# A change to a kernel

A Trainium2 kernel in Tile for eight cores. Each change is traced through the code before it is run; then its result is given, and at the end why.

## The reference

~~~python
import numpy as np
import jax
import jax.numpy as jnp
def _softmax(x, axis=-1):
    return jax.nn.softmax(x, axis=axis)
def _gelu(x):
    return jax.nn.gelu(x, approximate=True)
def _silu(x):
    return jax.nn.silu(x)
def _sigmoid(x):
    return jax.nn.sigmoid(x)
def _layernorm(x, axis=-1, eps=1e-05):
    m = jnp.mean(x, axis=axis, keepdims=True)
    v = jnp.var(x, axis=axis, keepdims=True)
    return (x - m) / jnp.sqrt(v + eps)
def _scatter_add(tgt, idx, src, axis=0):
    return tgt.at[idx].add(src)
def _segment_sum(src, seg, n):
    return jax.ops.segment_sum(src, seg, n)
kernel_name = 'mk_xattn_ffn_d1_seqx_r4_d457e2'
def setup_float32(seed: int=0):
    np.random.seed(seed)
    _w = jnp.asarray
    def _rec_inputs():
        import jax
        import jax.numpy as jnp
        _rk = jax.random.key(0)
        x = 7.22e-05 + 1 * jax.random.normal(jax.random.fold_in(_rk, 1), (4, 512, 512), jnp.float32)
        _lenS = 512 - jax.random.randint(jax.random.fold_in(_rk, 7), (4,), 0, max(1, 512 // 4) + 1, jnp.int32)
        _lenS2 = 512 - jax.random.randint(jax.random.fold_in(_rk, 8), (4,), 0, max(1, 512 // 4) + 1, jnp.int32)
        _ctx_1024P = jax.random.normal(jax.random.fold_in(_rk, 11), (4, 16, 256), jnp.float32)
        _ctx_1024c = jax.random.dirichlet(jax.random.fold_in(_rk, 511), 0.3 * jnp.ones((16,), jnp.float32), (4, 512))
        _ctx_1024t = jnp.einsum('bsk,bkd->bsd', _ctx_1024c, _ctx_1024P)
        _ctx_1024t = _ctx_1024t * jax.lax.rsqrt(jnp.mean(jnp.square(_ctx_1024t)) + 1e-12) * 0.953939
        ctx_1024 = 2.81802e-05 + 1.00001 * (_ctx_1024t + 0.3 * jax.random.normal(jax.random.fold_in(_rk, 611), (4, 512, 256), jnp.float32))
        return (x, ctx_1024)
    x, ctx_1024 = _rec_inputs()
    def _L0_xattn_setup():
        import jax, jax.numpy as jnp
        import numpy as np
        key = jax.random.key(0)
        ks = jax.random.split(key, 6)
        B, L, N, C, D = (8, 128, 512, 256, 128)
        return {'teacher_logits': jax.random.normal(ks[0], (B, L, N), dtype=jnp.float32), 'teacher_features': jax.random.normal(ks[1], (B, N, C), dtype=jnp.float32), 'Wq': jax.random.normal(ks[2], (D, C), dtype=jnp.float32) * (1.0 / np.sqrt(C)), 'bq': jnp.zeros((D,), dtype=jnp.float32), 'Wk': jax.random.normal(ks[3], (D, C), dtype=jnp.float32) * (1.0 / np.sqrt(C)), 'bk': jnp.zeros((D,), dtype=jnp.float32)}
    _L0_xattn_all = _L0_xattn_setup()
    _L0_xattn_in = {k: v for k, v in _L0_xattn_all.items() if k in ('Wq', 'bq', 'Wk', 'bk')}
    del _L0_xattn_all
    def _L0_ffn_setup():
        import jax, jax.numpy as jnp
        import numpy as np
        B, S, H = (2, 256, 512)
        E, K = (8, 2)
        I = 352
        IS = 1408
        WSCALE = 0.02
        key = jax.random.key(0)
        ks = jax.random.split(key, 9)
        f32 = jnp.float32
        return {'hidden_states': jax.random.normal(ks[0], (B, S, H), dtype=f32), 'gate_w': jax.random.normal(ks[1], (E, H), dtype=f32) * WSCALE, 'w_gate': jax.random.normal(ks[2], (E, H, I), dtype=f32) * WSCALE, 'w_up': jax.random.normal(ks[3], (E, H, I), dtype=f32) * WSCALE, 'w_down': jax.random.normal(ks[4], (E, I, H), dtype=f32) * WSCALE, 'sw_gate': jax.random.normal(ks[5], (H, IS), dtype=f32) * WSCALE, 'sw_up': jax.random.normal(ks[6], (H, IS), dtype=f32) * WSCALE, 'sw_down': jax.random.normal(ks[7], (IS, H), dtype=f32) * WSCALE, 'shared_gate_w': jax.random.normal(ks[8], (H, 1), dtype=f32) * WSCALE}
    _L0_ffn_all = _L0_ffn_setup()
    _L0_ffn_in = {k: v for k, v in _L0_ffn_all.items() if k in ('gate_w', 'w_gate', 'w_up', 'w_down', 'sw_gate', 'sw_up', 'sw_down', 'shared_gate_w')}
    del _L0_ffn_all
    return {'x': x, 'ctx_1024': ctx_1024, 'L0_xattn_Wq': _L0_xattn_in['Wq'], 'L0_xattn_bq': _L0_xattn_in['bq'], 'L0_xattn_Wk': _L0_xattn_in['Wk'], 'L0_xattn_bk': _L0_xattn_in['bk'], 'L0_ffn_gate_w': _L0_ffn_in['gate_w'], 'L0_ffn_w_gate': _L0_ffn_in['w_gate'], 'L0_ffn_w_up': _L0_ffn_in['w_up'], 'L0_ffn_w_down': _L0_ffn_in['w_down'], 'L0_ffn_sw_gate': _L0_ffn_in['sw_gate'], 'L0_ffn_sw_up': _L0_ffn_in['sw_up'], 'L0_ffn_sw_down': _L0_ffn_in['sw_down'], 'L0_ffn_shared_gate_w': _L0_ffn_in['shared_gate_w']}
def reference_float32(x, ctx_1024, L0_xattn_Wq, L0_xattn_bq, L0_xattn_Wk, L0_xattn_bk, L0_ffn_gate_w, L0_ffn_w_gate, L0_ffn_w_up, L0_ffn_w_down, L0_ffn_sw_gate, L0_ffn_sw_up, L0_ffn_sw_down, L0_ffn_shared_gate_w):
    import jax
    import jax.numpy as jnp
    def _L0_xattn_ref(teacher_logits, teacher_features, Wq, bq, Wk, bk):
        import jax, jax.numpy as jnp
        import numpy as np
        query = jnp.einsum('bnc,dc->bnd', teacher_features, Wq) + bq
        key = jnp.einsum('bnc,dc->bnd', teacher_features, Wk) + bk
        energy = jnp.einsum('bnd,bmd->bnm', query, key)
        attention = jax.nn.softmax(energy, axis=-1)
        x_m = jnp.einsum('bln,bmn->blm', teacher_logits, attention)
        return x_m
    def _L0_ffn_ref(hidden_states, gate_w, w_gate, w_up, w_down, sw_gate, sw_up, sw_down, shared_gate_w):
        import jax, jax.numpy as jnp
        import numpy as np
        B, S, H = (2, 256, 512)
        E, K = (8, 2)
        I = 352
        IS = 1408
        WSCALE = 0.02
        x = hidden_states
        logits = jnp.einsum('bsh,eh->bse', x, gate_w)
        probs = jax.nn.softmax(logits, axis=-1)
        top_w, top_i = jax.lax.top_k(probs, K)
        top_w = top_w / jnp.sum(top_w, axis=-1, keepdims=True)
        onehot = jax.nn.one_hot(top_i, E, dtype=x.dtype)
        combine = jnp.einsum('bsk,bske->bse', top_w, onehot)
        g = jnp.einsum('bsh,ehi->besi', x, w_gate)
        u = jnp.einsum('bsh,ehi->besi', x, w_up)
        h = jax.nn.silu(g) * u
        expert_out = jnp.einsum('besi,eih->besh', h, w_down)
        moe_out = jnp.einsum('besh,bse->bsh', expert_out, combine)
        sh = jax.nn.silu(x @ sw_gate) * (x @ sw_up)
        shared_out = sh @ sw_down
        shared_gate = jax.nn.sigmoid(x @ shared_gate_w)
        return moe_out + shared_out * shared_gate
    x = x + _L0_xattn_ref(_layernorm(x, axis=-1), ctx_1024, L0_xattn_Wq, L0_xattn_bq, L0_xattn_Wk, L0_xattn_bk)
    x = x + _L0_ffn_ref(_layernorm(x, axis=-1), L0_ffn_gate_w, L0_ffn_w_gate, L0_ffn_w_up, L0_ffn_w_down, L0_ffn_sw_gate, L0_ffn_sw_up, L0_ffn_sw_down, L0_ffn_shared_gate_w)
    return x
_drawn_inputs = setup_float32
def setup_float32(seed=0):
    import zlib
    import numpy as np
    out = dict(_drawn_inputs(seed))
    spreads = {'L0_xattn_bq': (0.0, 0.1), 'L0_xattn_bk': (0.0, 0.8)}
    factors = {'L0_ffn_gate_w': 2.869, 'L0_ffn_shared_gate_w': 7.884}
    for name, (base, spread) in spreads.items():
        noise = np.random.default_rng([zlib.crc32(name.encode()), seed]).standard_normal(out[name].shape)
        drawn = base * np.exp(spread * noise) if base else spread * noise
        out[name] = jnp.asarray(drawn.astype(out[name].dtype))
    for name, factor in factors.items():
        out[name] = (out[name] * factor).astype(out[name].dtype)
    return out
def setup_inputs():
    return {k: jnp.asarray(v).astype(jnp.bfloat16) for k, v in setup_float32(0).items()}
def reference(**inputs):
    out = reference_float32(**{k: v.astype(jnp.float32) for k, v in inputs.items()})
    return jax.tree.map(lambda v: v.astype(jnp.bfloat16), out)
~~~

## The kernel

This version passes the check below.

~~~python
import concourse.bass as bass
import concourse.tile as tile
from concourse import mybir
from concourse.masks import make_identity, make_upper_triangular
from concourse.libnrt import PhysicalAddress
from concourse.replica_groups import get_dma_mask_from_physical, logical_to_physical_core_id
BF = mybir.dt.bfloat16
F32 = mybir.dt.float32
I32 = mybir.dt.int32
ACT = mybir.ActivationFunctionType
ALU = mybir.AluOpType
AX = mybir.AxisListType
ET = mybir.EngineType
CAP = 52
def input_shard_spec():
    ab = ("core_a", "core_b")
    return {
        "x": (ab, "hbm", None),
        "ctx_1024": (ab, None, None),
    }
def kernel(tc, ins, outs):
    nc = tc.nc
    E, I, H, IS, L = 8, 352, 512, 1408, 256
    C = CAP
    x, ctx = ins["x"], ins["ctx_1024"]
    out = outs[0]
    ICH = [(0, 128), (128, 128), (256, 96)]
    with (
        tc.sbuf_pool(name="const", bufs=1) as cp,
        tc.sbuf_pool(name="wts", bufs=1) as wp,
        tc.sbuf_pool(name="work", bufs=2) as kp,
        tc.psum_pool(name="ps", bufs=2) as ps,
        tc.psum_pool(name="psb", bufs=4) as psb,
        tc.psum_pool(name="pso", bufs=1) as pso,
    ):
        ctx_sb = cp.tile([128, 4, 256], BF, name="ctx_sb")
        wqk = cp.tile([128, 2, 256], BF, name="wqk")
        x_sb = cp.tile([128, 2, H], BF, name="x_sb")
        bqk = cp.tile([128, 2], BF, name="bqk")
        gw_sb = cp.tile([9, H], BF, name="gw_sb")
        swg = wp.tile([128, 4, IS], BF, name="swg")
        swu = wp.tile([128, 4, IS], BF, name="swu")
        swd = wp.tile([128, 11, H], BF, name="swd")
        wg = wp.tile([128, E, 4, I], BF, name="wg")
        wu = wp.tile([128, E, 4, I], BF, name="wu")
        wd = wp.tile([128, E, 3, H], BF, name="wd")
        ident = cp.tile([128, 128], BF, name="ident")
        tri = cp.tile([128, 128], BF, name="tri")
        iota = cp.tile([128, E, 64], BF, name="iota")
        ones = cp.tile([128, 1], BF, name="ones")
        bqk_f = cp.tile([128, 2], F32, name="bqk_f")
        nhalf = cp.tile([128, 2], F32, name="nhalf")
        phalf = cp.tile([128, 2], F32, name="phalf")
        scr = cp.tile([128, 1], F32, name="scr")
        wz = cp.tile([128, 128], BF, name="wz")
        ctxT = cp.tile([128, 2, 512], BF, name="ctxT")
        wT = cp.tile([128, 4, 128], BF, name="wT")
        kT = cp.tile([128, 512], BF, name="kT")
        qT = cp.tile([128, 512], BF, name="qT")
        xT = [cp.tile([128, 4, 128], BF, name=f"xT{t}") for t in range(2)]
        dgx = [[cp.tile([128, 128], BF, name=f"dgx{t}{i}") for i in range(2)] for t in range(2)]
        aT = [cp.tile([128, 4, 128], BF, name=f"aT{j}") for j in range(4)]
        x2 = [cp.tile([128, H], F32, name=f"x2_{t}") for t in range(2)]
        x2n = [cp.tile([128, H], BF, name=f"x2n{t}") for t in range(2)]
        x2T = cp.tile([128, 4, L], BF, name="x2T")
        gwT = cp.tile([128, 4, 9], BF, name="gwT")
        selh = [cp.tile([128, 9], BF, name=f"selh{t}") for t in range(2)]
        comb = [cp.tile([128, 9, 1], F32, name=f"comb{t}") for t in range(2)]
        cov = [cp.tile([128, E], BF, name=f"cov{t}") for t in range(2)]
        flag = cp.tile([1, 1 + E], I32, name="flag")
        P = [cp.tile([128, E, 64], BF, name=f"P{t}") for t in range(2)]
        Pw = [cp.tile([128, 4, 2, 64], BF, name=f"Pw{t}") for t in range(2)]
        PT = [cp.tile([128, 4, 128], BF, name=f"PT{t}") for t in range(2)]
        xg = [cp.tile([128, E * 2 * C], BF, name=f"xg{k}") for k in range(4)]
        hT = cp.tile([128, E, 3, 2, 64], BF, name="hT")
        Y = [[cp.tile([128, H], BF, name=f"Y{t}_{q}") for q in range(4)] for t in range(2)]
        hs = [cp.tile([128, L], BF, name=f"hs{c}") for c in range(11)]
        u = [cp.tile([128, H], F32, name=f"u{t}") for t in range(2)]
        pieces = [(0, 0, 256), (0, 256, H), (1, 0, 256), (1, 256, H)]
        y = [cp.tile([128, c1 - c0], BF, name=f"y{i}") for i, (t, c0, c1) in enumerate(pieces)]
        recv = [cp.tile([128, 7, c1 - c0], BF, name=f"recv{i}") for i, (t, c0, c1) in enumerate(pieces)]
        def tps(srcs, rows=128, pool=None, name="p_b"):
            if pool is None:
                pt = ps.tile([128, len(srcs), 128], BF, name="pt", tag="tp")
            else:
                pt = pool.tile([128, len(srcs), 128], BF, name=name)
            for i, s in enumerate(srcs):
                nc.tensor.transpose(pt[:, i, :rows], s, ident[:rows, :rows])
            return pt[:, :, :rows]
        def warm(n, pool):
            w = ps.tile([128, 128], F32, name="pt", tag="tp") if pool is ps else pool.tile([128, 128], F32, name="acc0")
            for _ in range(n):
                nc.tensor.matmul(w[:], wz[:], wz[:], start=True, stop=True)
        with tc.manual_schedule(engines={ET.PE, ET.DVE, ET.Activation, ET.Pool, ET.SP}):
            nc.sync.dma_start(out=ctx_sb[:], in_=ctx[0].rearrange("(j p) c -> p j c", p=128))
            nc.sync.dma_start(out=wqk[:, 0, :], in_=ins["L0_xattn_Wq"][:, :])
            nc.sync.dma_start(out=wqk[:, 1, :], in_=ins["L0_xattn_Wk"][:, :])
            nc.sync.dma_start(out=x_sb[:], in_=x[0].rearrange("(t p) h -> p t h", p=128))
            nc.sync.dma_start(out=bqk[:, 0:1], in_=ins["L0_xattn_bq"].rearrange("(p o) -> p o", o=1))
            nc.sync.dma_start(out=bqk[:, 1:2], in_=ins["L0_xattn_bk"].rearrange("(p o) -> p o", o=1))
            nc.sync.dma_start(out=gw_sb[0:8, :], in_=ins["L0_ffn_gate_w"][:, :])
            nc.sync.dma_start(out=gw_sb[8:9, :], in_=ins["L0_ffn_shared_gate_w"].rearrange("h o -> o h"))
            sg_v = ins["L0_ffn_sw_gate"].rearrange("(k p) i -> p k i", p=128)
            su_v = ins["L0_ffn_sw_up"].rearrange("(k p) i -> p k i", p=128)
            for c0, c1 in ((0, 640), (640, IS)):
                nc.sync.dma_start(out=swg[:, :, c0:c1], in_=sg_v[:, :, c0:c1])
                nc.sync.dma_start(out=swu[:, :, c0:c1], in_=su_v[:, :, c0:c1])
            for e in range(E):
                nc.sync.dma_start(out=wg[:, e], in_=ins["L0_ffn_w_gate"][e].rearrange("(k p) i -> p k i", p=128))
                nc.sync.dma_start(out=wu[:, e], in_=ins["L0_ffn_w_up"][e].rearrange("(k p) i -> p k i", p=128))
                nc.sync.dma_start(out=wd[:, e, 0:2, :], in_=ins["L0_ffn_w_down"][e, 0:256].rearrange("(k p) h -> p k h", p=128))
                nc.sync.dma_start(out=wd[0:96, e, 2, :], in_=ins["L0_ffn_w_down"][e, 256:352])
            nc.sync.dma_start(out=swd[:], in_=ins["L0_ffn_sw_down"].rearrange("(k p) h -> p k h", p=128))
            nc.vector.memset(wz[:], 0.0)
            make_identity(nc, ident[:])
            nc.gpsimd.memset(nhalf[:], -0.5)
            nc.vector.memset(phalf[:], 0.5)
            nc.vector.memset(scr[:], 0.0)
            nc.vector.memset(ones[:], 1.0)
            for t in range(2):
                nc.vector.memset(selh[t][:, 8:9], 0.5)
            nc.scalar.activation(scr[:], scr[:], ACT.Exp)
            make_upper_triangular(nc, tri[:], val=2.0, diag=False)
            nc.gpsimd.iota(iota[:], pattern=[[0, E], [1, 64]], base=-256, channel_multiplier=0,
                           allow_small_or_imprecise_dtypes=True)
            nc.gpsimd.memset(iota[:, :, C:64], 1024.0)
            nc.gpsimd.memset(hT[:], 0.0)
            warm(22, pso)
            def ctx_t(h):
                return tps([ctx_sb[:, j, c * 128:(c + 1) * 128] for c in range(2) for j in (2 * h, 2 * h + 1)])
            def ctx_out(h, copy, p):
                copy(ctxT[:, :, h * 256:h * 256 + 256].rearrange("p c (j q) -> p c j q", j=2), p.rearrange("p (c j) q -> p c j q", c=2))
            def w_t(w):
                p = tps([wqk[:, w, c * 128:(c + 1) * 128] for c in range(2)], pool=psb)
                nc.vector.tensor_copy(wT[:, 2 * w:2 * w + 2, :], p)
            ctx_out(0, nc.scalar.copy, ctx_t(0))
            w_t(1)
            ctx_out(1, nc.vector.tensor_copy, ctx_t(1))
            w_t(0)
            sm = kp.tile([128, 2], F32, name="sm")
            sqo = kp.tile([128, 512], BF, name="sqo")
            nc.scalar.activation(sqo[:], x_sb[:, 0, :], ACT.Identity, accum_out=sm[:, 0:1])
            nc.scalar.activation(sqo[:], x_sb[:, 0, :], ACT.Square, accum_out=sm[:, 1:2])
            nc.vector.tensor_copy(bqk_f[:], bqk[:])
            pk = psb.tile([128, 512], F32, name="p_b")
            pq0 = psb.tile([128, 512], F32, name="p_b")
            pq = psb.tile([128, 512], F32, name="p_b")
            for h in range(2):
                hsl = slice(h * 256, h * 256 + 256)
                for c in range(2):
                    nc.tensor.matmul(pk[:, hsl], wT[:, 2 + c, :], ctxT[:, c, hsl], start=(c == 0), stop=(c == 1))
            for p, lo, hi in ((pq0, 0, 128), (pq, 128, 512)):
                for c in range(2):
                    nc.tensor.matmul(p[:, lo:hi], wT[:, c, :], ctxT[:, c, lo:hi], start=(c == 0), stop=(c == 1))
            nc.scalar.activation(kT[:], pk[:], ACT.Identity, bias=bqk_f[:, 1:2])
            mv1 = [kp.tile([128, 2], F32, name=f"mva{t}") for t in range(2)]
            ve1 = kp.tile([128, 2], F32, name="ve1")
            sd1 = kp.tile([128, 2], F32, name="sd1")
            rs1 = kp.tile([128, 2], F32, name="rs1")
            sdh = kp.tile([128, 2], BF, name="sdh")
            sdl = kp.tile([128, 2], F32, name="sdl")
            nm1 = kp.tile([128, 2], F32, name="nm1")
            sta = kp.tile([128, 6], F32, name="sta")
            nc.vector.tensor_scalar_mul(nm1[:, 0:1], sm[:, 0:1], -1.0 / H)
            nc.vector.tensor_scalar_mul(mv1[0][:, 0:1], sm[:, 0:1], 1.0 / H)
            nc.vector.tensor_scalar(mv1[0][:, 1:2], sm[:, 1:2], 1.0 / H, 1e-5, ALU.mult, ALU.add)
            nc.vector.tensor_scalar_add(qT[:, 0:128], pq0[:, 0:128], bqk_f[:, 0:1])
            nc.vector.scalar_tensor_tensor(ve1[:, 0:1], mv1[0][:, 0:1], nm1[:, 0:1], mv1[0][:, 1:2], ALU.mult, ALU.add)
            nc.vector.bn_stats(sta[:], x_sb[:, 1, :])
            def std1(t):
                ts = slice(t, t + 1)
                nc.gpsimd.tensor_tensor(sd1[:, ts], ve1[:, ts], phalf[:, 0:1], ALU.pow)
                nc.gpsimd.tensor_copy(sdh[:, ts], sd1[:, ts])
                nc.gpsimd.tensor_sub(sdl[:, ts], sd1[:, ts], sdh[:, ts])
                nc.gpsimd.tensor_scalar_mul(dgx[t][0][:], ident[:], sd1[:, ts])
                nc.gpsimd.tensor_scalar_mul(dgx[t][1][:], ident[:], sdl[:, ts])
            std1(0)
            pxT = [tps([x_sb[:, t, k * 128:(k + 1) * 128] for k in range(4)], pool=(None, pso)[t], name="acc1") for t in range(2)]
            nc.scalar.activation(qT[:, 128:512], pq[:, 128:512], ACT.Identity, bias=bqk_f[:, 0:1])
            nc.scalar.copy(xT[0][:], pxT[0])
            sc = []
            for j in range(4):
                p = psb.tile([128, 512], F32, name="p_b")
                nc.tensor.matmul(p[:], qT[:, j * 128:(j + 1) * 128], kT[:], start=True, stop=True)
                sc.append(p)
            pg = tps([gw_sb[:, k * 128:(k + 1) * 128] for k in range(4)], rows=9)
            ex = [kp.tile([128, 512], BF, name=f"ex{j}") for j in range(4)]
            zs = [kp.tile([128, 1], F32, name=f"z{j}") for j in range(4)]
            dgs = [kp.tile([128, 128], BF, name=f"dg{j}") for j in range(4)]
            nms = [kp.tile([128, 1], F32, name=f"nm{j}") for j in range(4)]
            def rowmax(j):
                nc.vector.reduce_max(nms[j][:], sc[j][:], axis=AX.X, negate=True)
                nc.scalar.activation(ex[j][:], sc[j][:], ACT.Exp, bias=nms[j][:], accum_out=zs[j][:])
            rz = [kp.tile([128, 1], F32, name=f"rz{j}") for j in range(4)]
            def recip(j):
                nc.vector.reciprocal(rz[j][:], zs[j][:])
            def diag(j):
                nc.vector.tensor_scalar_mul(dgs[j][:], ident[:], rz[j][:])
            pa = [None] * 4
            def a_t(j):
                if j == 3:
                    pa[3] = [pa3a, pa3b]
                    ph = pa[3]
                else:
                    pa[j] = ps.tile([128, 4, 128], F32, name="pt", tag="tp") if j else pa0
                    ph = [pa[j][:, 0:2, :], pa[j][:, 2:4, :]]
                for k in range(4):
                    nc.tensor.matmul(ph[k // 2][:, k % 2, :], ex[j][:, k * 128:(k + 1) * 128], dgs[j][:], start=True, stop=True)
            pa0 = psb.tile([128, 4, 128], F32, name="p_b")
            pa3a = psb.tile([128, 2, 128], F32, name="p_b")
            at01 = psb.tile([128, 2, 128], F32, name="p_b")
            pa3b = psb.tile([128, 2, 128], F32, name="p_b")
            at = [[None, None], [None, None]]
            def fl(t, h):
                return at[t][h][:].rearrange("p j q -> p (j q)")
            def at_x(t, h, pool):
                at[t][h] = at01 if (t, h) == (0, 1) else pool.tile([128, 2, 128], F32, name=f"acc{t}" if pool is pso else "p_b")
                for i in range(2):
                    nc.tensor.matmul(fl(t, h), dgx[t][i][:], x_sb[:, t, h * 256:h * 256 + 256], start=(i == 0), stop=False)
            def attn(j, t):
                for k in range(4):
                    nc.tensor.matmul(at[t][j // 2][:, j % 2, :], xT[t][:, k, :], aT[j][:, k, :], start=False, stop=(j % 2 == 1 and k == 3))
            sts = [kp.tile([128, 2, 6], F32, name=f"stb{t}") for t in range(2)]
            mvb = kp.tile([128, 2, 2], F32, name="mvb")
            ve5 = kp.tile([128, 2], F32, name="ve5")
            veb = kp.tile([128, 2], F32, name="veb")
            rsb = kp.tile([128, 2], F32, name="rsb")
            nmr = kp.tile([128, 2], F32, name="nmr")
            def x2_stats(t, h):
                nc.vector.bn_stats(sts[t][:, h, :], fl(t, h))
            def x2_copy(t, h):
                nc.scalar.activation(x2[t][:, h * 256:h * 256 + 256], fl(t, h), ACT.Identity,
                                     bias=nm1[:, t:t + 1], scale=rs1[:, t:t + 1])
            def x2_rstd(t):
                nc.vector.bn_aggr(mvb[:, t, :], sts[t][:])
                nc.gpsimd.tensor_tensor(veb[:, t:t + 1], mvb[:, t, 1:2], ve5[:, t:t + 1], ALU.add)
                nc.gpsimd.tensor_tensor(rsb[:, t:t + 1], veb[:, t:t + 1], nhalf[:, 0:1], ALU.pow)
            rowmax(0)
            nc.vector.bn_aggr(mv1[1][:], sta[:])
            rowmax(1)
            nc.vector.tensor_scalar_add(ve1[:, 1:2], mv1[1][:, 1:2], 1e-5)
            rowmax(2)
            std1(1)
            nc.gpsimd.tensor_tensor(rs1[:], ve1[:], nhalf[:], ALU.pow)
            rowmax(3)
            recip(0)
            recip(1)
            at_x(0, 0, pso)
            at_x(0, 1, psb)
            nc.vector.tensor_copy(gwT[:], pg)
            diag(0)
            a_t(0)
            diag(1)
            a_t(1)
            recip(2)
            diag(2)
            a_t(2)
            recip(3)
            nc.scalar.copy(aT[0][:], pa[0][:])
            diag(3)
            a_t(3)
            attn(0, 0)
            nc.vector.tensor_copy(aT[1][:], pa[1][:])
            nc.scalar.copy(aT[2][:], pa[2][:])
            nc.vector.tensor_copy(aT[3][:, 2:4, :], pa[3][1][:])
            nc.scalar.copy(aT[3][:, 0:2, :], pa[3][0][:])
            nc.scalar.activation(scr[:], scr[:], ACT.Silu)
            nc.vector.tensor_copy(xT[1][:], pxT[1])
            for j in range(1, 4):
                attn(j, 0)
            at_x(1, 0, pso)
            at_x(1, 1, psb)
            for j in range(4):
                attn(j, 1)
            x2c = [kp.tile([128, H], BF, name=f"x2c{t}") for t in range(2)]
            dg2 = [kp.tile([128, 128], BF, name=f"dgr{t}") for t in range(2)]
            def x2_scale(t):
                nc.vector.tensor_scalar_mul(dg2[t][:], ident[:], rsb[:, t:t + 1])
            def x2_neg(t):
                nc.vector.tensor_scalar_mul(nmr[:, t:t + 1], mvb[:, t, 0:1], -1.0)
            def x2_cent(t, h):
                nc.scalar.activation(x2c[t][:, h * 256:h * 256 + 256], fl(t, h), ACT.Identity, bias=nmr[:, t:t + 1])
            x2_stats(0, 0)
            nc.vector.tensor_scalar_mul(ve5[:], ve1[:], 1e-5)
            x2_stats(0, 1)
            x2_rstd(0)
            x2_neg(0)
            for t in range(2):
                nc.vector.scalar_tensor_tensor(nm1[:, t:t + 1], mv1[t][:, 0:1], -1.0, rs1[:, t:t + 1], ALU.mult, ALU.mult)
            x2_cent(0, 0)
            x2_cent(0, 1)
            x2_copy(0, 1)
            x2_stats(1, 0)
            x2_scale(0)
            x2_stats(1, 1)
            x2_rstd(1)
            x2_neg(1)
            warm(4, ps)
            def gu_sh(c, p, t0, t1):
                for w, W in enumerate((swg, swu)):
                    for k in range(4):
                        nc.tensor.matmul(p[:, w, t0:t1], W[:, k, c * 128:(c + 1) * 128], x2T[:, k, t0:t1],
                                         start=(k == 0), stop=(k == 3))
            def act_sh(c, p):
                s = kp.tile([128, L], BF, name="s_g", bufs=4)
                nc.scalar.activation(s[:], p[:, 0, :], ACT.Silu)
                nc.vector.tensor_mul(hs[c][:], s[:], p[:, 1, :])
            thp, m8s = [], []
            def router_a(t):
                p = ps.tile([128, 9], F32, name="pt", tag="tp")
                for k in range(4):
                    nc.tensor.matmul(p[:], x2T[:, k, t * 128:(t + 1) * 128], gwT[:, k, :], start=(k == 0), stop=(k == 3))
                m8 = kp.tile([128, 8], F32, name=f"m8{t}")
                nc.vector.max(m8[:], p[:, 0:8])
                nc.vector.tensor_scalar(selh[t][:, 0:8], p[:, 0:8], m8[:, 1:2], 0.5, ALU.is_ge, ALU.mult)
                nb = kp.tile([128, 1], F32, name=f"nb{t}")
                nc.vector.tensor_scalar(nb[:], m8[:, 0:1], m8[:, 1:2], -0.5, ALU.add, ALU.mult)
                th = kp.tile([128, 9], F32, name=f"th{t}")
                nc.scalar.activation(th[:, 0:8], p[:, 0:8], ACT.Tanh, bias=nb[:])
                nc.scalar.activation(th[:, 8:9], p[:, 8:9], ACT.Tanh, scale=0.5)
                thp.append(th)
            def router_b(t):
                pos = ps.tile([128, E], F32, name="pt", tag="tp")
                nc.tensor.matmul(pos[:], tri[:], selh[t][:, 0:8], start=True, stop=True)
                pm = kp.tile([128, E, 1], BF, name=f"pm{t}")
                nc.vector.scalar_tensor_tensor(pm[:, :, 0], selh[t][:, 0:8], -512.0, pos[:], ALU.mult, ALU.add)
                nc.vector.tensor_tensor(P[t][:], iota[:], pm[:].broadcast_to([128, E, 64]), ALU.is_equal)
                nc.vector.scalar_tensor_tensor(comb[t][:, :, 0], thp[t][:], 1.0, selh[t][:], ALU.add, ALU.mult)
                nc.vector.scalar_tensor_tensor(cov[t][:], pos[:], C - 0.5, comb[t][:, 0:8, 0], ALU.is_ge, ALU.mult)
            pc = [psb.tile([128, 2, L], F32, name="p_b") for _ in range(3)]
            def x2_t(t):
                for h in range(2):
                    p = ps.tile([128, 2, 128], F32, name="pt", tag="tp")
                    for k in range(2):
                        nc.tensor.matmul(p[:, k, :], x2c[t][:, (2 * h + k) * 128:(2 * h + k + 1) * 128], dg2[t][:], start=True, stop=True)
                    (nc.scalar.copy if h else nc.vector.tensor_copy)(x2T[:, 2 * h:2 * h + 2, t * 128:(t + 1) * 128], p[:])
            x2_t(0)
            nc.vector.tensor_scalar(x2c[1][:, 0:256], fl(1, 0), mvb[:, 1, 0:1], None, ALU.subtract)
            x2_cent(1, 1)
            x2_copy(1, 1)
            x2_scale(1)
            router_a(0)
            gu_sh(0, pc[0], 0, 128)
            gu_sh(1, pc[1], 0, 128)
            x2_t(1)
            gu_sh(2, pc[2], 0, 128)
            router_a(1)
            for t in range(2):
                nc.gpsimd.tensor_scalar_mul(x2n[t][:], x2c[t][:], rsb[:, t:t + 1])
            gu_sh(0, pc[0], 128, L)
            act_sh(0, pc[0])
            gu_sh(1, pc[1], 128, L)
            act_sh(1, pc[1])
            router_b(0)
            gu_sh(2, pc[2], 128, L)
            act_sh(2, pc[2])
            def shared_gu(c):
                p = psb.tile([128, 2, L], F32, name="p_b")
                gu_sh(c, p, 0, L)
                act_sh(c, p)
            shared_gu(3)
            router_b(1)
            shared_gu(4)
            for t in range(2):
                pw4 = P[t][:].rearrange("p (q r) s -> p q r s", r=2)
                cb4 = comb[t][:, 0:8, :].rearrange("p (q r) o -> p q r o", r=2)
                for r in range(2):
                    nc.gpsimd.tensor_mul(Pw[t][:, :, r ^ t, :], pw4[:, :, r, :], cb4[:, :, r, :].broadcast_to([128, 4, 64]))
            def gather(t, k):
                p = psb.tile([128, E, C], F32, name="p_b")
                nc.tensor.matmul(p[:], x2n[t][:, k * 128:(k + 1) * 128], P[t][:, :, 0:C], start=True, stop=True)
                xv = xg[k][:].rearrange("p (q r) -> p q r", q=4)
                pv = p[:].rearrange("p (q r) s -> p q r s", r=2)
                if t == 0:
                    nc.scalar.copy(xv[:, :, 0:C], pv[:, :, 0, :])
                    nc.vector.tensor_copy(xv[:, :, 3 * C:4 * C], pv[:, :, 1, :])
                else:
                    (nc.scalar.copy if k % 2 else nc.vector.tensor_copy)(
                        xv[:, :, C:3 * C].rearrange("p q (r s) -> p q r s", r=2), pv)
            for i, c in enumerate(range(5, 11)):
                for j in ((0,), (1, 2), (3,), (4, 5), (6,), (7,))[i]:
                    gather(j // 4, j % 4)
                shared_gu(c)
            x2_copy(0, 0)
            x2_copy(1, 0)
            pf = ps.tile([1, 2, E], F32, name="pt", tag="tp")
            for t in range(2):
                nc.tensor.matmul(pf[:, t, :], ones[:], cov[t][:], start=True, stop=True)
            fm = kp.tile([1, 1 + E], F32, name="fm")
            nc.vector.reduce_max(fm[:, 0:1], pf[:].rearrange("p t e -> p (t e)"), axis=AX.X)
            nc.vector.reduce_max(fm[:, 1:1 + E], pf[:].rearrange("p t e -> p e t"), axis=AX.X)
            nc.vector.tensor_scalar(flag[:], fm[:], 0.0, None, ALU.is_gt)
            def down(e):
                p = ps.tile([128, H], F32, name="pt", tag="tp")
                for i, (o, m) in enumerate(ICH):
                    nc.tensor.matmul(p[:], hT[:m, e, i, :, :].rearrange("p a s -> p (a s)"), wd[:m, e, i, :],
                                     start=(i == 0), stop=(i == 2))
                a = e % 2
                nc.scalar.copy(Y[a][e // 2][0:64, :], p[0:64, :])
                nc.vector.tensor_copy(Y[1 - a][e // 2][64:128, :], p[64:128, :])
            for e in range(E):
                for i, (o, m) in enumerate(ICH):
                    p = psb.tile([128, 2, 2 * C], F32, name="p_b")
                    for w, W in enumerate((wg, wu)):
                        for k in range(4):
                            nc.tensor.matmul(p[:m, w, :], W[:, e, k, o:o + m], xg[k][:, e * 2 * C:(e + 1) * 2 * C],
                                             start=(k == 0), stop=(k == 3))
                    s = kp.tile([128, 2, C], BF, name="s_e", bufs=4)
                    nc.scalar.activation(s[:m], p[:m, 0, :].rearrange("p (a s) -> p a s", a=2), ACT.Silu)
                    nc.vector.tensor_mul(hT[:m, e, i, :, 0:C], s[:m], p[:m, 1, :].rearrange("p (a s) -> p a s", a=2))
                if e == 0:
                    for t in range(2):
                        p = tps([Pw[t][:, q].rearrange("p r s -> p (r s)") for q in range(4)])
                        nc.vector.tensor_copy(PT[t][:], p)
                else:
                    down(e - 1)
            def shared_down(i, lo, hi):
                t, c0, c1 = pieces[i]
                if lo == 0:
                    sh[i] = pso.tile([128, 256], F32, name=f"acc{i % 2}")
                for c in range(lo, hi):
                    nc.tensor.matmul(sh[i][:], hs[c][:, t * 128:(t + 1) * 128], swd[:, c, c0:c1], start=(c == 0), stop=(c == 10))
            sh = [None] * 4
            shared_down(0, 0, 3)
            down(E - 1)
            shared_down(0, 3, 11)
        fv = nc.values_load(flag[0:1, 0:1], min_val=0, max_val=1)
        with tc.If(fv != 0, preferred_fallthrough_block=False):
            with tc.For_i(0, E, 1) as e:
                fe = nc.values_load(flag[0:1, bass.ds(e + 1, 1)], min_val=0, max_val=1)
                with tc.If(fe != 0):
                    es = bass.ds(e, 1)
                    p = ps.tile([128, L], F32, name="pt", tag="tp")
                    for t in range(2):
                        nc.tensor.matmul(p[:, t * 128:(t + 1) * 128], cov[t][:, es].broadcast_to([128, 128]), ident[:],
                                         start=True, stop=True)
                    cb = kp.tile([128, L], BF, name="cb")
                    nc.scalar.copy(cb[:], p[:])
                    acc = [psb.tile([128, 512], F32, name="p_b") for t in range(2)]
                    for i, (o, m) in enumerate(ICH):
                        p = psb.tile([128, 2, L], F32, name="p_b")
                        for w, W in enumerate((wg, wu)):
                            for k in range(4):
                                nc.tensor.matmul(p[:m, w, :], W[:, es, k, o:o + m].rearrange("p a m -> p (a m)"), x2T[:, k, :],
                                                 start=(k == 0), stop=(k == 3))
                        s = kp.tile([128, L], BF, name="s_g", bufs=4)
                        nc.scalar.activation(s[:m], p[:m, 0, :], ACT.Silu)
                        h0 = kp.tile([128, L], BF, name="h0")
                        nc.vector.tensor_mul(h0[:m], s[:m], p[:m, 1, :])
                        h1 = kp.tile([128, L], BF, name="h1")
                        nc.vector.tensor_mul(h1[:m], h0[:m], cb[:m])
                        for t in range(2):
                            nc.tensor.matmul(acc[t][:], h1[:m, t * 128:(t + 1) * 128], wd[:m, es, i, :].rearrange("p a h -> p (a h)"),
                                             start=(i == 0), stop=(i == 2))
                    for t in range(2):
                        nc.vector.tensor_add(x2[t][:], acc[t][:], x2[t][:])
        ov = out.rearrange("b (s t p) h -> t p (b s) h", s=2, t=2)
        with tc.collective(replica_groups=[list(range(8))], shared_outs=[r[:] for r in recv], sems=9) as tcc:
            for i, (t, c0, c1) in enumerate(pieces):
                cs = slice(c0, c1)
                if i > 0:
                    shared_down(i, 0, 11)
                moe = psb.tile([128, c1 - c0], F32, name="p_b")
                for q in range(4):
                    nc.tensor.matmul(moe[:], PT[t][:, q, :], Y[t][q][:, cs], start=(q == 0), stop=(q == 3))
                nc.vector.scalar_tensor_tensor(u[t][:, cs], sh[i][:], comb[t][:, 8, :], x2[t][:, cs], ALU.mult, ALU.add)
                nc.vector.tensor_add(y[i][:], moe[:], u[t][:, cs])
                for arm in tc.SwitchCoreId([ET.Pool, ET.SP, ET.Activation], n=128):
                    rank = arm.logical % 8
                    root = logical_to_physical_core_id(arm.logical - rank, arm.node_id_4, trn_type="TRN2")
                    groups = ((1, 3, nc.sync), (3, 7, nc.sync), (7, 8, nc.scalar)) if i == 3 else ((1, 7, nc.sync), (7, 8, nc.scalar))
                    if rank == 0:
                        if i == 0:
                            tcc.wait_entry_barrier(synchronizes=[recv[0][:]])
                        nc.scalar.dma_start(out=ov[t][:, 0, cs], in_=y[i][:])
                        for g, (r0, r1, eng) in enumerate(groups):
                            total = 0
                            for r in range(r0, r1):
                                src = logical_to_physical_core_id(arm.logical + r, arm.node_id_4, trn_type="TRN2")
                                total += bin(get_dma_mask_from_physical(src, root)).count("1")
                            part = recv[i][:, r0 - 1:r1 - 1, :]
                            tcc.wait_inc(tcc.sems[2 * i + g], total, acquire=[part])
                            eng.dma_start(out=ov[t][:, r0:r1, cs], in_=part)
                    else:
                        pa = PhysicalAddress.from_phys(root)
                        tcc.remote_dma(recv[i][:, rank - 1, :], y[i][:], remote_sem=tcc.sems[2 * i + (rank >= 7) + (rank >= 3 and i == 3)], pid=pa.pnc, routing_id=pa.rid,
                                       dma_engine_mask=get_dma_mask_from_physical(arm.pa.phys, root))
~~~

## The check

Each version is built for the chip and then run in the instruction-level simulator with its race detector on. The run must end, and the outputs must be finite and agree with the reference within bounds. A version can fail by a data race, a semaphore race, a deadlock, NaN or inf, wrong values, a read of memory that it has not written, or a refusal by the build. The simulator fills memory that was never written with NaN and refuses most reads of bytes that still belong to an earlier tile. Tile gives a tile its slot at its first write; tiles of one tag take their slots in the order in which the code first writes them, while other ready work may be reordered; a deadlock over slots is found when the kernel is built. The race detector takes semaphore waits and drains, with what follows from them, as order. Queue order serves between TensorE's matmuls and transposes, except in the row-tile case below; on another engine it does not order a compute instruction's write after an earlier compute instruction's read, whatever the distance. It also counts as data races, when nothing orders them, two engines on one PSUM bank and 32-partition quadrant, reads included; two matmuls from different row tiles of one tiling mode into one bank and quadrant; and two Pool instructions in which different Q7 cores both read or both write the same 16 partitions, the cores being counted from each operand's start partition. A wait on an engine's compute instruction covers its earlier compute instructions. Most reads of SBUF or PSUM bytes last written under another tensor's name are refused, padding included.

## Change 1, to the kernel above

~~~diff
--- before.py
+++ after.py
@@ -11,7 +11,8 @@
 ALU = mybir.AluOpType
 AX = mybir.AxisListType
 ET = mybir.EngineType
-CAP = 52
+CAP = 56
+CAP2 = 92
 def input_shard_spec():
     ab = ("core_a", "core_b")
     return {
@@ -21,7 +22,7 @@
 def kernel(tc, ins, outs):
     nc = tc.nc
     E, I, H, IS, L = 8, 352, 512, 1408, 256
-    C = CAP
+    W, C2 = CAP, CAP2
     x, ctx = ins["x"], ins["ctx_1024"]
     out = outs[0]
     ICH = [(0, 128), (128, 128), (256, 96)]
@@ -46,7 +47,8 @@
         wd = wp.tile([128, E, 3, H], BF, name="wd")
         ident = cp.tile([128, 128], BF, name="ident")
         tri = cp.tile([128, 128], BF, name="tri")
-        iota = cp.tile([128, E, 64], BF, name="iota")
+        iota = [cp.tile([128, E, 64], BF, name=f"iota{t}") for t in range(2)]
+        two = cp.tile([128, 128], BF, name="two")
         ones = cp.tile([128, 1], BF, name="ones")
         bqk_f = cp.tile([128, 2], F32, name="bqk_f")
         nhalf = cp.tile([128, 2], F32, name="nhalf")
@@ -71,7 +73,7 @@
         P = [cp.tile([128, E, 64], BF, name=f"P{t}") for t in range(2)]
         Pw = [cp.tile([128, 4, 2, 64], BF, name=f"Pw{t}") for t in range(2)]
         PT = [cp.tile([128, 4, 128], BF, name=f"PT{t}") for t in range(2)]
-        xg = [cp.tile([128, E * 2 * C], BF, name=f"xg{k}") for k in range(4)]
+        xg = [cp.tile([128, E * C2], BF, name=f"xg{k}") for k in range(4)]
         hT = cp.tile([128, E, 3, 2, 64], BF, name="hT")
         Y = [[cp.tile([128, H], BF, name=f"Y{t}_{q}") for q in range(4)] for t in range(2)]
         hs = [cp.tile([128, L], BF, name=f"hs{c}") for c in range(11)]
@@ -117,13 +119,15 @@
             nc.vector.memset(phalf[:], 0.5)
             nc.vector.memset(scr[:], 0.0)
             nc.vector.memset(ones[:], 1.0)
+            nc.vector.memset(two[:], 2.0)
             for t in range(2):
                 nc.vector.memset(selh[t][:, 8:9], 0.5)
             nc.scalar.activation(scr[:], scr[:], ACT.Exp)
             make_upper_triangular(nc, tri[:], val=2.0, diag=False)
-            nc.gpsimd.iota(iota[:], pattern=[[0, E], [1, 64]], base=-256, channel_multiplier=0,
-                           allow_small_or_imprecise_dtypes=True)
-            nc.gpsimd.memset(iota[:, :, C:64], 1024.0)
+            for t in range(2):
+                nc.gpsimd.iota(iota[t][:], pattern=[[0, E], [1 - 2 * t, 64]], base=-256 + t * (W - 1), channel_multiplier=0,
+                               allow_small_or_imprecise_dtypes=True)
+                nc.gpsimd.memset(iota[t][:, :, W:64], 1024.0)
             nc.gpsimd.memset(hT[:], 0.0)
             warm(22, pso)
             def ctx_t(h):
@@ -297,9 +301,9 @@
             x2_neg(1)
             warm(4, ps)
             def gu_sh(c, p, t0, t1):
-                for w, W in enumerate((swg, swu)):
+                for w, M in enumerate((swg, swu)):
                     for k in range(4):
-                        nc.tensor.matmul(p[:, w, t0:t1], W[:, k, c * 128:(c + 1) * 128], x2T[:, k, t0:t1],
+                        nc.tensor.matmul(p[:, w, t0:t1], M[:, k, c * 128:(c + 1) * 128], x2T[:, k, t0:t1],
                                          start=(k == 0), stop=(k == 3))
             def act_sh(c, p):
                 s = kp.tile([128, L], BF, name="s_g", bufs=4)
@@ -320,13 +324,26 @@
                 nc.scalar.activation(th[:, 8:9], p[:, 8:9], ACT.Tanh, scale=0.5)
                 thp.append(th)
             def router_b(t):
-                pos = ps.tile([128, E], F32, name="pt", tag="tp")
-                nc.tensor.matmul(pos[:], tri[:], selh[t][:, 0:8], start=True, stop=True)
+                pos = ps.tile([128, 2, E], F32, name="pt", tag="tp")
+                nc.tensor.matmul(pos[:, 0, :], tri[:], selh[t][:, 0:8], start=True, stop=True)
+                sel = selh[t][:, 0:8]
+                if t == 1:
+                    nc.tensor.matmul(pos[:, 1, :], tri[:], selh[1][:, 0:8], start=True, stop=False)
+                    nc.tensor.matmul(pos[:, 1, :], two[:], selh[0][:, 0:8], start=False, stop=True)
+                    selk = kp.tile([128, E], BF, name="selk")
+                    nc.vector.scalar_tensor_tensor(selk[:], pos[:, 1, :], C2 - 0.5, sel, ALU.is_lt, ALU.mult)
+                    sel = selk[:]
                 pm = kp.tile([128, E, 1], BF, name=f"pm{t}")
-                nc.vector.scalar_tensor_tensor(pm[:, :, 0], selh[t][:, 0:8], -512.0, pos[:], ALU.mult, ALU.add)
-                nc.vector.tensor_tensor(P[t][:], iota[:], pm[:].broadcast_to([128, E, 64]), ALU.is_equal)
+                nc.vector.scalar_tensor_tensor(pm[:, :, 0], sel, -512.0, pos[:, 0, :], ALU.mult, ALU.add)
+                nc.vector.tensor_tensor(P[t][:], iota[t][:], pm[:].broadcast_to([128, E, 64]), ALU.is_equal)
                 nc.vector.scalar_tensor_tensor(comb[t][:, :, 0], thp[t][:], 1.0, selh[t][:], ALU.add, ALU.mult)
-                nc.vector.scalar_tensor_tensor(cov[t][:], pos[:], C - 0.5, comb[t][:, 0:8, 0], ALU.is_ge, ALU.mult)
+                if t == 1:
+                    late = kp.tile([128, E], F32, name="late")
+                    nc.vector.tensor_scalar(late[:], pos[:, 1, :], C2 - 0.5, None, ALU.is_ge)
+                    nc.vector.scalar_tensor_tensor(late[:], pos[:, 0, :], W - 0.5, late[:], ALU.is_ge, ALU.max)
+                    nc.gpsimd.tensor_mul(cov[1][:], late[:], comb[1][:, 0:8, 0])
+                else:
+                    nc.vector.scalar_tensor_tensor(cov[0][:], pos[:, 0, :], W - 0.5, comb[0][:, 0:8, 0], ALU.is_ge, ALU.mult)
             pc = [psb.tile([128, 2, L], F32, name="p_b") for _ in range(3)]
             def x2_t(t):
                 for h in range(2):
@@ -366,17 +383,15 @@
                 cb4 = comb[t][:, 0:8, :].rearrange("p (q r) o -> p q r o", r=2)
                 for r in range(2):
                     nc.gpsimd.tensor_mul(Pw[t][:, :, r ^ t, :], pw4[:, :, r, :], cb4[:, :, r, :].broadcast_to([128, 4, 64]))
-            def gather(t, k):
-                p = psb.tile([128, E, C], F32, name="p_b")
-                nc.tensor.matmul(p[:], x2n[t][:, k * 128:(k + 1) * 128], P[t][:, :, 0:C], start=True, stop=True)
-                xv = xg[k][:].rearrange("p (q r) -> p q r", q=4)
-                pv = p[:].rearrange("p (q r) s -> p q r s", r=2)
-                if t == 0:
-                    nc.scalar.copy(xv[:, :, 0:C], pv[:, :, 0, :])
-                    nc.vector.tensor_copy(xv[:, :, 3 * C:4 * C], pv[:, :, 1, :])
-                else:
-                    (nc.scalar.copy if k % 2 else nc.vector.tensor_copy)(
-                        xv[:, :, C:3 * C].rearrange("p q (r s) -> p q r s", r=2), pv)
+            def gather(f, k):
+                p = psb.tile([128, 4, C2], F32, name="p_b")
+                fs = slice(4 * f, 4 * f + 4)
+                for t, lo, hi in ((0, 0, W), (1, C2 - W, W), (1, W, C2)):
+                    w0 = t * (C2 - W)
+                    nc.tensor.matmul(p[:, :, lo:hi], x2n[t][:, k * 128:(k + 1) * 128], P[t][:, fs, lo - w0:hi - w0],
+                                     start=(lo != C2 - W), stop=(t == 1))
+                (nc.scalar.copy if k % 2 else nc.vector.tensor_copy)(
+                    xg[k][:, f * 4 * C2:(f + 1) * 4 * C2], p[:].rearrange("p e s -> p (e s)"))
             for i, c in enumerate(range(5, 11)):
                 for j in ((0,), (1, 2), (3,), (4, 5), (6,), (7,))[i]:
                     gather(j // 4, j % 4)
@@ -400,14 +415,16 @@
                 nc.vector.tensor_copy(Y[1 - a][e // 2][64:128, :], p[64:128, :])
             for e in range(E):
                 for i, (o, m) in enumerate(ICH):
-                    p = psb.tile([128, 2, 2 * C], F32, name="p_b")
-                    for w, W in enumerate((wg, wu)):
+                    p = psb.tile([128, 2, C2], F32, name="p_b")
+                    for w, M in enumerate((wg, wu)):
                         for k in range(4):
-                            nc.tensor.matmul(p[:m, w, :], W[:, e, k, o:o + m], xg[k][:, e * 2 * C:(e + 1) * 2 * C],
+                            nc.tensor.matmul(p[:m, w, :], M[:, e, k, o:o + m], xg[k][:, e * C2:(e + 1) * C2],
                                              start=(k == 0), stop=(k == 3))
-                    s = kp.tile([128, 2, C], BF, name="s_e", bufs=4)
-                    nc.scalar.activation(s[:m], p[:m, 0, :].rearrange("p (a s) -> p a s", a=2), ACT.Silu)
-                    nc.vector.tensor_mul(hT[:m, e, i, :, 0:C], s[:m], p[:m, 1, :].rearrange("p (a s) -> p a s", a=2))
+                    s = kp.tile([128, C2], BF, name="s_e", bufs=4)
+                    nc.scalar.activation(s[:m], p[:m, 0, :], ACT.Silu)
+                    for t in range(2):
+                        w0 = t * (C2 - W)
+                        nc.vector.tensor_mul(hT[:m, e, i, t, 0:W], s[:m, w0:w0 + W], p[:m, 1, w0:w0 + W])
                 if e == 0:
                     for t in range(2):
                         p = tps([Pw[t][:, q].rearrange("p r s -> p (r s)") for q in range(4)])
@@ -439,9 +456,9 @@
                     acc = [psb.tile([128, 512], F32, name="p_b") for t in range(2)]
                     for i, (o, m) in enumerate(ICH):
                         p = psb.tile([128, 2, L], F32, name="p_b")
-                        for w, W in enumerate((wg, wu)):
+                        for w, M in enumerate((wg, wu)):
                             for k in range(4):
-                                nc.tensor.matmul(p[:m, w, :], W[:, es, k, o:o + m].rearrange("p a m -> p (a m)"), x2T[:, k, :],
+                                nc.tensor.matmul(p[:m, w, :], M[:, es, k, o:o + m].rearrange("p a m -> p (a m)"), x2T[:, k, :],
                                                  start=(k == 0), stop=(k == 3))
                         s = kp.tile([128, L], BF, name="s_g", bufs=4)
                         nc.scalar.activation(s[:m], p[:m, 0, :], ACT.Silu)
~~~

### Trace

1. The diff, hunk by hunk.
- `CAP = 56`, `CAP2 = 92`, bound as `W, C2`; the name `C` goes.
- `iota` becomes two tiles; `two` (128×128 BF) is new.
- `xg` shrinks from 832 to 736 columns.
- `two` gets a DVE memset of 2.0; two iotas run on Pool, the second descending, with 1024 in columns 56 to 63.
- The loop name `W` becomes `M` in three places.
- `router_b`: `pos` is [128, 2, E] on tag "tp"; for t = 1 it adds two matmuls, `selk` and `late`, and moves `cov[1]` to Pool.
- `gather(f, k)`: one psb tile [128, 4, 92], three matmuls, one copy into `xg`.
- Experts: `p` is [128, 2, 92], `s` is [128, 92], and two multiplies fill `hT`.

2. Names and space. Is an old `C` or a shadowed `W` left? Every use of `C` (`xg`, iota memset, `cov`, `gather`, expert loop) is replaced, and all three `for w, W` loops now bind `M`, so `W` stays 56 throughout. SBUF grows by 1024 + 256 bytes for `iota` and `two`, plus two small tiles, and loses 768 bytes in `xg`. No concern.

3. Iota values. For t = 0, column s holds -256 + s. For t = 1, base is -256 + 55 = -201 with step -1, so column 55 holds -256. Columns 56 to 63 would reach -264, where bf16 is no longer exact for every integer, but `memset(iota[t][:, :, W:64], 1024.0)` replaces them. A selected token has `pm` = 0.5 × -512 + pos = -256 + pos. Tile 0 lands in column pos; tile 1 in column 55 - pos, which is shared slot 36 + 55 - pos = 91 - pos. An unselected token has pos ≥ 0 and matches neither negative values nor 1024.

4. Router matmuls in one bank. Does the second `start=True` spoil `pos[:, 0, :]`? The Trainium skill's PSUM page says that the flag clears bits over the bank and not data, and `pos[:, 0, :]` takes no further matmul. The `two` product then adds onto the columns just written: 2.0 × 0.5 summed over 128 rows is n0, tile 0's count. So `pos[:, 1, :]` = p1 + n0. Both operands are written earlier (memset, `router_a(0)`). Sound.

5. Collisions of slots. Tile 1 is kept when p1 + n0 < 91.5, so its slot 91 - p1 is at least n0, beyond every tile 0 slot. A token with `selk` = 0 has `pm` ≥ 0 and no match. `late` is 1 when p1 + n0 ≥ 92 or p1 ≥ 56, exactly the tokens without a slot, so `cov[1]` sends them to the fallback. Each DVE instruction takes only one PSUM tensor. The Pool multiply reads `late` and `comb`, both SBUF, all from partition 0. The in-place `late` update is element by element. Closed.

6. Gather for f = 0, k = 0. Matmul one writes slots 0:56 of four experts with start. Matmul two (lo = 36, start False) adds `P[1][:, 0:4, 0:20]` onto 36:56, whose bits are set. Matmul three writes 56:92 with start from columns 20:56, clearing bits of finished columns only. The tile takes 4 × 92 × 4 = 1472 bytes, one bank, and all 368 columns are written. The copy fills `xg[0][:, 0:368]`; f = 1 fills 368:736. `x2n[1]` and `P[1]` are emitted before the first gather. Do all reads stay written? Yes: expert 7 reads 644:736.

7. Expert columns. Each w writes 92 columns, and `s` and `p` are read within 0:92: window 0 is 0:56, window 1 is 36:92. The `hT` padding 56:64 is zero from `memset(hT[:], 0.0)`. Finite and in bounds. Both windows hold some of the other tile's tokens in 36:56, but a zero row in that tile's `P` discards them.

8. Which half of `hT` belongs to which tile for odd experts? The old gather put t = 0 at `xv[:, :, 0:C]` (even expert, half 0) and at `3 * C:4 * C` (odd expert, half 1), and t = 1 at `C:3 * C` (even expert half 1, odd expert half 0). So odd experts carried tile 1 first. The consumers are built on that: `Pw[t][:, :, r ^ t, :]` puts tile 1's odd expert (r = 1, t = 1) in half 0 and tile 0's odd expert in half 1. `down` matches with `Y[a][e // 2][0:64, :]` and `Y[1 - a][e // 2][64:128, :]`, `a = e % 2`.

9. Does the new code keep the swap? The write is `hT[:m, e, i, t, 0:W]` with `w0 = t * (C2 - W)`, with no dependence on e. The new gather has the same layout for every expert.
- e = 0: half 0 is tile 0, going to `Y[0][0][0:64]`; `Pw[0]` r = 0 is half 0. Right.
- e = 1: half 0 is tile 0's window, and a = 1 sends `p[0:64]` to `Y[1][0][0:64]`. `PT[1]` rows 0:64 hold `P[1]` for expert 1, so a tile 1 token takes the row of a tile 0 slot. `Y[0][0][64:128]` receives tile 1's window and meets tile 0's weights.
- e = 7: a = 1, q = 3, the same swap.
The diff alters neither `Pw` nor `down`. All four odd experts deliver the outputs of other tokens.

10. Is it large enough to see? With weights of spread 0.02, gate and up products have spread about 0.45, `h` about 0.11 and an expert output about 0.04. Swapped rows affect roughly half of the selected contributions, weighted by the combine factors, for an error near 0.03 against an output of spread a little above 1: about two percent overall, more on single elements. The bounds are not printed. The error is systematic, above bf16 rounding of 0.4 percent, and replaces the very term computed.

11. Synchronisation elsewhere. `Y`, `PT`, `cov` and `flag` keep their writers and readers through Tile's tracking, the tag order is unchanged in kind, and the collective block is untouched. Nothing met earlier stops the run.

12. Forecast. The router, slots and bank bits close; the odd-expert half order is certain on every schedule and yields finite, misassigned MoE terms. The remaining doubt is only the width of the bounds. Wrong values are expected.

Verdict before the run: it gives wrong values (chance of passing: 7 in 100).

### Result

The version gave wrong values.

~~~text
AssertionError: relative error 2.150957e-02 > 2e-2
assert 0.021509570601069127 < 0.02
~~~

## Trying a fix

Step 9 found the fault. The relative error 2.150957e-02, just over the bound 2e-2, is consistent with its odd-expert swap: `hT[:m, e, i, t, 0:W]` ignores e. The half must be `t ^ (e % 2)`, which `Pw` and `down` already expect; changing this single writer leaves both consumers intact.

~~~diff
--- before.py
+++ after.py
@@ -425,5 +425,5 @@
                     for t in range(2):
                         w0 = t * (C2 - W)
-                        nc.vector.tensor_mul(hT[:m, e, i, t, 0:W], s[:m, w0:w0 + W], p[:m, 1, w0:w0 + W])
+                        nc.vector.tensor_mul(hT[:m, e, i, t ^ (e % 2), 0:W], s[:m, w0:w0 + W], p[:m, 1, w0:w0 + W])
                 if e == 0:
                     for t in range(2):
~~~

For odd e, tile 1's window enters half 0 and tile 0's enters half 1, matching `Pw` at `r ^ t` and the two copies in `down`. Even experts are unchanged. Both halves are still written once, with 56 columns each, so no space or ordering changes. The remaining risk is a second numerical fault hidden under an error so near 2e-2; the slot arithmetic and gather flags close when recounted. Chance of passing: 93 in 100.

The patched version passed the check.

The run confirms that the half order was the fault and that nothing else in the change breaks the check's bounds; the patched version was not run on a chip. The patch cures the fault and gives up nothing of the change: the caps, shared slots and windows stay. Exchanging the halves in `Pw` for odd experts would not do instead: both experts of a pair would then write the same half of `Pw[t]`.

## Why change 1 failed

The half order of `hT` must agree with `Pw` and `down` for each parity of `e`. The rule comes from the code: `Pw` places its columns by `r ^ t`, and `down` picks its destination by `a = e % 2`. Before the change the old gather supplied that order, so the expert loop could write `hT` without naming a tile. A chip would compute the same misassignment, since it is arithmetic and not timing.

The trace in hindsight. The forecast was right. Steps 8 and 9 decided it, by matching the half order of `hT` with `Pw` and `down`.

Step 9 is false in "All four odd experts deliver the outputs of other tokens" as a full account: many of the slots are empty. With 32 tokens per tile, the mean of 128 × 2 / 8, tile 1 occupies slots 60 to 91. Its tokens then read slots 24 to 55, of which 32 to 55 hold nothing: 24 of 32.

Step 7 is false in "a zero row in that tile's `P`": slots are columns of `P`, and the zero row is in `PT`. Step 11 is inexact in saying that `cov` keeps its writers: `cov[1]` moves to Pool, as step 1 lists, and Tile tracks the new writer all the same.

Step 10 rested on a guess at spreads and on an unprinted bound. The first result settles that doubt, by a narrow margin. The patched version's pass bears out the steps that cleared the router, the slots and the bank bits, as far as the check reaches.

To carry over. When a change replaces a packing step whose layout depends on parity, compare the new writer's half order with every unchanged consumer for one even and one odd index.
